# A change to a kernel

A Trainium2 kernel in raw Bass. Each change is traced through the code before it is run; then its result is given, and at the end why.

## The inputs

From the reference program:

~~~python
kernel_name = 'mk_vit_tower_d2_tok_img1024_r4_3e6fa6'
~~~

The reference program's inputs, by name, type and shape:

~~~text
x: float32 [16, 3, 112, 112]
L0_tok_W: float32 [256, 768]
L0_attn_Wq: float32 [256, 256]
L0_attn_Wk: float32 [256, 256]
L0_attn_Wv: float32 [256, 256]
L0_attn_Wb: float32 [256, 4]
L0_attn_conv_q: float32 [4, 256]
L0_attn_conv_k: float32 [4, 256]
L0_attn_conv_v: float32 [4, 256]
L0_attn_g_rms: float32 [64]
L0_attn_Wo: float32 [256, 256]
L0_attn_ln_g: float32 [256]
L0_attn_ln_b: float32 [256]
L0_ffn_wr: float32 [256, 8]
L0_ffn_br: float32 [8]
L0_ffn_w1: float32 [8, 256, 1024]
L0_ffn_b1: float32 [8, 1024]
L0_ffn_w2: float32 [8, 1024, 256]
L0_ffn_b2: float32 [8, 256]
L1_attn_norm_in_w: float32 [256]
L1_attn_conv_w: float32 [256, 1, 4]
L1_attn_conv_b: float32 [256]
L1_attn_q_w: float32 [256, 1024]
L1_attn_k_w: float32 [256, 1024]
L1_attn_v_w: float32 [256, 1024]
L1_attn_out_w: float32 [1024, 256]
L1_attn_alpha_w: float32 [256, 1024]
L1_attn_alpha_b: float32 [1024]
L1_attn_beta_w: float32 [256, 16]
L1_attn_beta_b: float32 [16]
L1_attn_head_norm_w: float32 [16, 64]
L1_attn_u1_w: float32 [256, 64]
L1_attn_u1_b: float32 [64]
L1_attn_u2_w: float32 [64, 256]
L1_attn_u2_b: float32 [256]
L1_attn_ff_norm_w: float32 [256]
L1_attn_ff_w1: float32 [256, 1024]
L1_attn_ff_w3: float32 [256, 1024]
L1_attn_ff_w2: float32 [1024, 256]
L1_ffn_w1: float32 [1024, 256]
L1_ffn_b1: float32 [1024]
L1_ffn_w2: float32 [256, 1024]
L1_ffn_b2: float32 [256]
~~~

## The kernel

This version passes the check below. Parts that the changes do not touch are left out, as marked.

~~~python
import concourse.bass as bass
from concourse import mybir
from contextlib import ExitStack
F32 = mybir.dt.float32
BF16 = mybir.dt.bfloat16
I32 = mybir.dt.int32
E4M3 = mybir.dt.float8e4
E5M10 = mybir.dt.float16
ALU = mybir.AluOpType
ACT = mybir.ActivationFunctionType
AX = mybir.AxisListType
P = 128
B, T, TP = 16, 49, 64
D, KT = 256, 2
BP, HB = B // 2, B // 2
HN = HB * T
PATCH, PK = 768, 6
E, FF, FT = 8, 1024, 8
# ... lines 19 to 24 stand in the diff
PAR, _at = {}, 0
for _name, _n in (("convq", 8), ("convk", 8), ("convv", 8), ("g_rms", 1), ("ln_g", 2), ("ln_b", 2),
                  ("norm_in", 2), ("conv_w", 8), ("conv_b", 2), ("alpha_b", 8), ("head_norm", 8),
# ... lines 28 to 31 left out
CON, _at = {}, 0
for _name, _n in (("mean", P), ("pick", 62), ("ident", P), ("tie", E), ("eps5", 1), ("eps6", 1),
                  ("ones", P), ("upto_rows", P), ("valid", 1), ("first", 1), ("second", 1), ("pad_rows", B // 2), ("sizes", 7), ("tiles", 14)):
    CON[_name] = (_at, _n)
# ... lines 36 to 42 stand in the diff
def tower(nc, patches, tok_w, qkv0_w, wo0, small_w, moe_w1, moe_w2, moe_b1, moe_b2, rows, params, consts, masks,
          qka_w, v_w, out_w, u2_w, ff_w13, ff_w2, ffn_w1, ffn_w2, out):
    ctx = ExitStack()
    with ctx:
        def sb(name, cols, dt=F32):
            return ctx.enter_context(nc.sbuf_tensor(name, [P, cols], dt))
        def sem(name):
            return ctx.enter_context(nc.semaphore(name))
# ... lines 51 to 53 left out
        small = sb("small", 2 * (4 + 8 + 16 + 64))
# ... lines 55 to 58 left out
        Y = sb("Y", KT * B * TP)[:, :].rearrange("p (k b t) -> p k b t", k=KT, b=B)
        work = sb("work", 4 * B * TP)
        WK = work[:, :].rearrange("p (s b t) -> p s b t", s=4, b=B)
        XC, SQ = WK[:, 0:2], WK[:, 2:4]
        sd = sb("sd", 2 * HN)[:, :].rearrange("p (n b t) -> p n b t", n=2, b=HB)
        ss = sb("ss", B * TP)[:, :].rearrange("p (b t) -> p b t", b=B)
        sys_cols = sb("sys_cols", 2 * 2 * 2 * BL)[:, :].rearrange("p (k c t) -> p k c t", k=2, c=2)
        root = sb("root", 2 * P)
# ... lines 67 to 77 left out
        def at(off, n):
            assert off + n <= AR, (off, n)
            return arena[:, off:off + n]
        PS = ctx.enter_context(nc.psum_tensor("PS", [P, 8, 512], F32))
        def bank(i, p=slice(0, P)):
            return PS[p, i, 0:HN].rearrange("p (b t) -> p b t", b=HB)
        def c(name):
            return con[:, CON[name][0]:CON[name][0] + CON[name][1]]
        def mask(name):
            return msk[:, MASK[name][0]:MASK[name][0] + MASK[name][1]]
        def pcol(name, j=0, p=slice(0, P)):
            return par[p, PAR[name][0] + j:PAR[name][0] + j + 1]
        def half(x, n, t0=0):
            if len(x.shape) == 3:
                return x[:, HB * n:HB * n + HB, t0:t0 + T]
            return x[:, :, HB * n:HB * n + HB, t0:t0 + T]
        def over(x, k):
            return x.unsqueeze(1).broadcast_to([x.shape[0], k] + list(x.shape[1:]))
# ... lines 96 to 123 left out
        MW1 = [w[:, 0:2048].rearrange("p (k n) -> p k n", k=KT) for w in MW]
        MW2 = [w[:, 2048:4096].rearrange("p (f n) -> p f n", f=FT) for w in MW]
# ... lines 126 to 133 stand in the diff
        NS1, TS1, TX1 = at(S0, BL * 4 * BL), at(S0 + 2500, BL * 4 * BL), at(S0 + 5000, BL * P)
        U1 = at(S0 + 8200, H1 * BP * T).rearrange("p (h b t) -> p h b t", h=H1, b=BP)
# ... lines 136 to 147 stand in the diff
        FW13 = at(S0, KT * 2 * 1024).rearrange("p (k c n) -> p k c n", k=KT, c=2)
        FW2 = at(S0 + 4096, FT * D).rearrange("p (f n) -> p f n", f=FT)
# ... lines 150 to 163 left out
        zeroed = sem("zeroed")
        fill_ready = sem("fill_ready")
        def spin(n, i):
            for _ in range(n):
                nc.tensor.matmul(PS[:, i, 0:2 * P], fill[:, 0:P], fill, start=True, stop=True)
# ... lines 169 to 229 left out
        class Delta:
# ... lines 231 to 259 left out
            def pool(self, pool):
# ... lines 261 to 265 left out
                for g in range(self.NGO):
# ... lines 267 to 271 left out
                    for k in range(2):
                        nc.gpsimd.tensor_tensor(
                            self.TX[:, t, :, k * BL:(k + 1) * BL], self.TS[:, t, :, k * BL:(k + 1) * BL],
                            sys_cols[0:self.S, 1, :, k * BL + t.start:k * BL + t.stop].rearrange("p c t -> p t c")
                            .unsqueeze(3).broadcast_to([self.S, n, 2, BL]), ALU.mult).then_inc(self.s["scaled"], 1)
                for h in range(self.nh):
                    self.wait(pool, "z_kept", h + 1)
                    w = self.W[:, :, h * DH:(h + 1) * DH]
                    nc.gpsimd.tensor_tensor(w, w, self.ZT[h % 2], ALU.subtract).then_inc(self.s["w_kept"], 1)
            @property
# ... lines 282 to 291 stand in the diff
                        self.wait(pe, "lengths", self.n_lengths)
                        nc.tensor.transpose(PS[0:self.S, 5, 0:P], beta_k[:, 0:self.S], c("ident"))
                        nc.tensor.transpose(PS[0:self.S, 5, P:2 * P], inv_k[:, 0:self.S], c("ident")) \
# ... lines 295 to 301 left out
            def dve_solve(self, dve):
                S = self.S
# ... lines 304 to 352 left out
            def pe_out(self, pe):
                S = self.S
# ... lines 355 to 364 left out
            def act_roots(self, act):
                S = self.S
# ... lines 367 to 374 stand in the diff
                self.wait(act, "turned_in", self.NGI)
                nc.scalar.activation(self.Am, self.Am, ACT.Copy, scale=c("first")).then_inc(self.s["a_masked"], 1)
# ... lines 377 to 387 left out
            def part(self, cc, n=T):
                return slice(TP * cc, TP * cc + n)
            def kept(self, eng, what, h):
# ... lines 391 to 446 left out
                def project(f):
                    self.wait(pe, "y_kept", 2 * (f + 1))
                    for u in range(4):
                        m = nc.tensor.matmul(bank(4 + u), self.OW[:, f, (u // 2) * P:(u // 2 + 1) * P],
                                             half(self.OT[:, f], u % 2), start=(f == 0), stop=(f == n - 1))
                    m.then_inc(self.s["proj_mm"], 1)
# ... lines 453 to 546 left out
        qk_sq, qk_sum, qk_done = [sem("qk0_" + x) for x in ("squared", "summed", "kept")]
# ... lines 548 to 557 left out
        gathered = [sem(f"answers_gathered{i}") for i in range(BP // 2)]
        stored = [sem(f"answers_stored{i}") for i in range(2)]
        xs_loaded = [sem(f"rows_loaded{i}") for i in range(3)]
        xt_mm, xt_kept, up_mm, gelu, down_mm, y_kept, y_turned, moe_res = [
            sem("moe_" + x) for x in ("rows_turned", "rows_kept", "up", "gelu", "down", "kept",
                                      "turned", "res")]
        ln_d = Norm(H, X, "eps5")
# ... lines 565 to 573 stand in the diff
        ow_kept = sem("ow_kept")
        rms_ff = Norm(X, None, "eps6", center=False)
        rff = sem("rms_ff_out")
        ff_mm, ff_silu, ff_g, ff_down, ff_res = [sem("ff_" + x) for x in ("mm", "silu", "gated", "down", "res")]
        ln_e = Norm(H, X, "eps5")
        wq_kept, bq_step, l_mm, l_quant, l_down, l_kept, fin = [
# ... lines 580 to 608 stand in the diff
            return nc.vector.tensor_copy(sc[:, 4], PS[:, 5, 0:BP * E].rearrange("p (b e) -> p b e", b=BP))
# ... lines 610 to 653 left out
        def _(sp):
# ... lines 655 to 683 left out
            for j in range(NT):
                sp.wait_ge(y_kept, j + 1)
                sp.dma_start(answers[j * P:(j + 1) * P, :], YS[:, j % 2]).then_inc(stored[j % 2], 16)
                if j + 3 < NT:
                    sp.wait_ge(xt_mm, j + 1)
                    load_rows(j + 3)
                if j + NW < NT:
# ... lines 691 to 697 stand in the diff
            sp.dma_start(FW13, ff_w13).then_inc(loads["ff13"], 16)
            sp.dma_start(FW2, ff_w2).then_inc(loads["ff2"], 16)
            sp.dma_start(LW1, ffn_w1).then_inc(loads["ffn1"], 16)
            sp.dma_start(LW2, ffn_w2).then_inc(loads["ffn2"], 16)
# ... lines 702 to 708 left out
        def _(pool):
            nc.gpsimd.memset(ZR, 0.0).then_inc(zeroed, 1)
            for x in (CV, KQ, VF):
                nc.gpsimd.memset(x, 0.0).then_inc(zeroed, 1)
            for x in (X, Y, ss, A0, PT0):
# ... lines 714 to 720 stand in the diff
            for b in range(BP):
# ... lines 722 to 726 left out
            for b in range(BP):
                pool.indirect_dma_start(YG[:, b], None, answers,
# ... lines 729 to 780 stand in the diff
            act.wait_ge(loads["consts"], 96)
            for u in range(4):
                act.wait_ge(tok_mm, u + 1)
                nc.scalar.activation(half(H[:, u // 2], u % 2), bank(u), ACT.Copy).then_inc(tok_kept, 1)
            ln_a.act(act)
            act.wait_ge(zeroed, 2)
# ... lines 787 to 810 left out
            for j in range(NT):
# ... lines 812 to 814 left out
                for f in range(FT):
                    if f % 4 == 0:
                        act.wait_ge(up_mm, 2 * j + f // 4 + 1)
                    nc.scalar.activation(G[:, j % 2, f], PS[:, 4 + 2 * (j % 2) + f // 4, (f % 4) * P:(f % 4 + 1) * P],
                                         ACT.Gelu, bias=MB1[j % NW][:, f:f + 1]).then_inc(gelu, 1)
            ln_d.act(act)
            rms_in.act(act, wait_on(Norm.s["done"], ln_d.vc + 2))
            for k in range(KT):
                act.wait_ge(conv1, 4 * (k + 1))
# ... lines 824 to 848 stand in the diff
                nc.scalar.activation(sd[0:DH, n], bank(5 + n, slice(0, DH)), ACT.Silu,
                                     bias=pcol("u1_b", 0, slice(0, DH))).then_inc(gate_act, 1)
            for u in range(4):
                act.wait_ge(gate_mm, 3 + u)
                nc.scalar.activation(half(Y[:, u // 2], u % 2), bank(7), ACT.Sigmoid,
                                     bias=pcol("u2_b", u // 2)).then_inc(gate_act, 1)
# ... lines 855 to 865 left out
            for f in range(FT):
# ... lines 867 to 869 left out
                nc.scalar.activation(HQ[:, f % 4].rearrange("p (n x) -> p n x", n=2),
                                     PS[:, 4 + 2 * (f % 2):6 + 2 * (f % 2), 0:HN], ACT.Relu,
                                     bias=pcol("ffn_b1", f), saturate=False).then_inc(l_quant, 1)
            act.wait_ge(bq_step, 2)
            for v in range(4):
                k, n = v // 2, v % 2
                act.wait_ge(l_down, FT + v)
                nc.scalar.activation(YQ[:, k, HB * n:HB * n + HB], bank(v), ACT.Identity,
                                     bias=pcol("ffn_b2", k)).then_inc(l_kept, 1)
        @block.tensor
        def _(pe):
# ... lines 881 to 902 left out
            pe.wait_ge(zeroed, 9)
            for b in range(BP):
                for k in range(KT):
                    m = nc.tensor.matmul(PS[:, 0, b * H0:(b + 1) * H0],
                                         X[:, k, 2 * b:2 * b + 2].rearrange("p b t -> p (b t)"), wb0[:, k],
# ... lines 908 to 919 stand in the diff
                if b >= 4:
                    pe.wait_ge(v0_kept, b - 3)
                for k in range(KT):
# ... lines 923 to 929 stand in the diff
                if u >= 2:
                    pe.wait_ge(pairs0_kept, 2 * (u - 1))
                for hd in range(2):
# ... lines 933 to 973 left out
                    m = nc.tensor.transpose(PS[:, j % 2, k * P:(k + 1) * P], XS[:, j % 3, k * P:(k + 1) * P], c("ident"))
# ... lines 975 to 1011 left out
                    m = nc.tensor.transpose(PS[:, 4 + b % 4, k * P:(k + 1) * P], YG[:, b, k * P:(k + 1) * P], c("ident"))
# ... lines 1013 to 1017 left out
            for b in range(BP):
                for k in range(KT):
                    m = nc.tensor.matmul(PS[:, 0, b * H1:(b + 1) * H1],
# ... lines 1021 to 1087 stand in the diff
                if u >= 4:
                    pe.wait_ge(v1_kept, u - 3)
                for k in range(KT):
                    m = nc.tensor.matmul(PS[:, 4 + u % 4, :], Y[:, k, 2 * b:2 * b + 2].rearrange("p b t -> p (b t)"),
# ... lines 1092 to 1109 stand in the diff
                for k in range(KT):
                    m = nc.tensor.matmul(bank(5 + n, slice(0, DH)), u1[:, k], half(X[:, k], n),
# ... lines 1112 to 1173 left out
        def _(dve):
# ... lines 1175 to 1177 left out
            dve.wait_ge(zeroed, 9)
            ln_a.dve(dve)
            taps = ("convq", "convk", "convv")
            dst0 = [KQ[:, 0, 1], KQ[:, 1, 1], KQ[:, 0, 0], KQ[:, 1, 0], VF[:, 0], VF[:, 1]]
# ... lines 1182 to 1190 stand in the diff
                nc.vector.tensor_tensor(W0[:, b].rearrange("p (h v) -> p h v", h=H0),
                                        PS[:, b % 4, 0:D].rearrange("p (h v) -> p h v", h=H0),
                                        bt.broadcast_to([P, H0, DH]), ALU.mult).then_inc(v0_kept, 1)
            for u in range(4):
                g, q_ = u // 2, u % 2
                dve.wait_ge(pairs0_mm, u + 1)
                src = PS[:, 2 * (u % 2):2 * (u % 2) + 2, 0:8 * T].rearrange("p h (b c t) -> p h b c t", b=4, c=2)
# ... lines 1198 to 1240 left out
            for n in range(2):
                rms_in.dve_invert(dve, n)
                for k in range(KT):
                    nc.vector.scalar_tensor_tensor(XP1[:, k, HB * n:HB * n + HB, 3:52], half(X[:, k], n),
                                                   pcol("norm_in", k), sd[:, n], ALU.mult, ALU.mult).then_inc(cvw, 1)
            dve.wait_ge(cvw, 5)
            for k in range(KT):
                conv(dve, Y[:, k, :, 0:T], XP1[:, k], "conv_w", TAPS * k, pcol("conv_b", k), conv1, 4 * k)
            dve.wait_ge(b1_mm, 1)
            nc.vector.tensor_tensor(beta_tok[:, :].rearrange("p (h b) -> p h b", h=H1),
# ... lines 1251 to 1257 stand in the diff
                bt = beta_tok[:, :].rearrange("p (h b) -> p h b", h=H1)[:, 8 * n:8 * n + 8, b:b + 1]
# ... lines 1259 to 1322 stand in the diff
            for u in range(4):
                k, n = u // 2, u % 2
                nc.vector.tensor_tensor(half(Y[:, k], n), half(Y[:, k], n), bank(4 + u), ALU.mult).then_inc(ow_kept, 1)
# ... lines 1326 to 1333 left out
            for f in range(FT):
                for n in range(2):
                    dve.wait_ge(ff_silu, 2 * f + n + 1)
                    g_ = G1[:, f % 3, n * HN:(n + 1) * HN]
# ... lines 1338 to 1364 left out
def _constants(np):
# ... lines 1366 to 1385 left out
    def mput(name, f, toks):
        for i in range(T):
            for s, t in enumerate(toks):
                m[i, MASK[name][0] + s] = m[TP + i, MASK[name][0] + s] = f(i, t)
# ... lines 1390 to 1398 stand in the diff
    import concourse.bacc as bacc
# ... lines 1400 to 1414 left out
    small = np.concatenate([_tiles(np, a[k], KT).reshape(P, -1) for k in
# ... lines 1416 to 1446 left out
~~~

## The check

Each version is built for the chip and then run in the instruction-level simulator with its race detector on. The run must end, and the outputs must be finite and agree with the reference within bounds. A version can fail by a data race, a semaphore race, a deadlock, NaN or inf, wrong values, a read of memory that it has not written, or a refusal by the build. The simulator fills memory that was never written with NaN and refuses most reads of bytes that still belong to an earlier tile. The race detector takes semaphore waits and drains, with what follows from them, as order. Queue order serves between TensorE's matmuls and transposes, except in the row-tile case below; on another engine it does not order a compute instruction's write after an earlier compute instruction's read, whatever the distance. It also counts as data races, when nothing orders them, two engines on one PSUM bank and 32-partition quadrant, reads included; two matmuls from different row tiles of one tiling mode into one bank and quadrant; and two Pool instructions in which different Q7 cores both read or both write the same 16 partitions, the cores being counted from each operand's start partition. A wait on an engine's compute instruction covers its earlier compute instructions. Most reads of SBUF or PSUM bytes last written under another tensor's name are refused, padding included.

## Change 1, to the kernel above

~~~diff
--- before.py
+++ after.py
@@ -19,6 +19,7 @@
 H0, H1, DH = 4, 16, 64
 TAPS = 4
 LEVELS = (1, 2, 4, 8, 16, 32)
+LAG = 3
 NT = 14
 BL = 25
 NSLOT = 24
@@ -36,7 +37,7 @@
     _at += _n
 NCON = _at
 MASK, _at = {}, 0
-for _name, _n in [("strict", T), ("upto", T), ("diag", T)] + [(f"level{h}", NSLOT) for h in LEVELS]:
+for _name, _n in [("strict", T), ("upto", T), ("diag", T)] + [(f"level{h}", NSLOT) for h in LEVELS[:4]]:
     MASK[_name] = (_at, _n)
     _at += _n
 NMASK = _at
@@ -126,8 +127,8 @@
         MB1 = [at(18592 + 8 * i, 8) for i in range(NW)]
         MB2 = [at(18592 + 8 * NW + D * i, D) for i in range(NW)]
         ZR = at(24608, NT * D)
-        A1 = at(0, H1 * BP * T).rearrange("p (h b t) -> p h b t", h=H1, b=BP)
-        PT1 = at(6272, H1 * BP * T).rearrange("p (h b t) -> p h b t", h=H1, b=BP)
+        AP1 = at(0, H1 * BP * 2 * T).rearrange("p (h b c t) -> p h b c t", h=H1, b=BP, c=2)
+        A1, PT1 = AP1[:, :, :, 0], AP1[:, :, :, 1]
         W1 = at(12544, BP * H1 * DH).rearrange("p (b n) -> p b n", b=BP)
         OT1 = at(0, FT * B * T).rearrange("p (k b t) -> p k b t", k=FT, b=B)
         S0 = 12544 + 8192
@@ -136,12 +137,10 @@
         D1 = at(S0, H1 * BP * DH).rearrange("p (h b v) -> p h b v", h=H1, b=BP)
         XP1 = at(S0, KT * B * 52).rearrange("p (k b t) -> p k b t", k=KT, b=B)
         big = B * TP
-        QB = [at(S0 + i * big, big).rearrange("p (b t) -> p b t", b=B) for i in range(2)]
-        KB = [at(S0 + (2 + i) * big, big).rearrange("p (b t) -> p b t", b=B) for i in range(2)]
-        PB = [at(S0 + (4 + i) * big, big).rearrange("p (b t) -> p b t", b=B) for i in range(2)]
-        SB = at(S0 + 6 * big, big).rearrange("p (b t) -> p b t", b=B)
-        KI = [at(S0 + (7 + i) * big, big).rearrange("p (b t) -> p b t", b=B) for i in range(2)]
-        MV = [at(S0 + 9 * big + i * 768, 768).rearrange("p (b c s) -> p b c s", b=B, c=2) for i in range(2)]
+        NSET, BT = 4, B * T
+        K_SET = [at(S0 + 4 * BT * i, BT).rearrange("p (b t) -> p b t", b=B) for i in range(NSET)]
+        KQ_SET = [at(S0 + 4 * BT * i + BT, 2 * BT).rearrange("p (c b t) -> p c b t", c=2, b=B) for i in range(NSET)]
+        DECAY_SET = [at(S0 + 4 * BT * i + 3 * BT, BT).rearrange("p (b t) -> p b t", b=B) for i in range(NSET)]
         VW = at(S0 + 10752, KT * 1024).rearrange("p (k n) -> p k n", k=KT)
         OW = at(S0 + 8200 + 6272, FT * D).rearrange("p (f n) -> p f n", f=FT)
         GW = [at(S0 + 12800 + i * KT * 3 * P, KT * 3 * P).rearrange("p (k c n) -> p k c n", k=KT, c=3) for i in range(2)]
@@ -282,10 +281,9 @@
             def n_lengths(self):
                 return 4 + (self.root_add is not None)
             def pe_in(self, pe):
-                for b in range(BP):
-                    m = nc.tensor.transpose(PS[:, 4, b * 32:(b + 1) * 32],
-                                            ss[0:32, 2 * b:2 * b + 2].rearrange("p b t -> p (b t)"),
-                                            c("ident")[0:32, 0:32])
+                for m_ in range(4):
+                    m = nc.tensor.transpose(PS[:, 4, m_ * P:(m_ + 1) * P],
+                                            ss[:, 2 * m_:2 * m_ + 2].rearrange("p b t -> p (b t)"), c("ident"))
                 m.then_inc(self.s["sums_turned"], 1)
                 for g in range(self.NGI):
                     if g == 3:
@@ -367,8 +365,8 @@
                 self.wait(act, "sums_turned", 1)
                 for i in range(2):
                     nc.scalar.activation(
-                        root[:, i * S:(i + 1) * S].rearrange("p (h b) -> p b h", h=self.nh),
-                        PS[:, 4, 0:BP * 32].rearrange("p (b k h) -> p b k h", b=BP, k=2)[:, :, i, 0:self.nh],
+                        root[:, i * S:(i + 1) * S].rearrange("p (h n m) -> p n m h", h=self.nh, n=2),
+                        PS[:, 4, :].rearrange("p (m k n h) -> p k n m h", m=4, k=2, n=2)[:, i, :, :, 0:self.nh],
                         ACT.Sqrt, bias=self.root_bias).then_inc(self.s["rooted"], 1)
             def act_out(self, act):
                 S = self.S
@@ -565,9 +563,9 @@
         rms_in = Norm(X, None, "eps6", center=False)
         cvw, conv1, silu1 = sem("conv1_in"), sem("conv1"), sem("silu1")
         b1_mm, b1_added, b1_kept, v1_mm, v1_kept = sem("beta1_mm"), sem("beta1_added"), sem("beta1_kept"), sem("v1_mm"), sem("v1_kept")
-        g_mm, g_kept, g_sq, g_sum, g_norm = [sem("g_" + x) for x in ("mm", "kept", "squared", "summed", "added")]
-        lv_mm, lv_kept, lv_dec, lv_kd, lv_qd = [sem("level_" + x) for x in ("mm", "kept", "decays", "k", "q")]
-        dg_mm = sem("diagonal_mm")
+        g_mm, g_copied, g_kept, g_sum, ss_kept = [sem("g_" + x) for x in ("mm", "copied", "kept", "summed", "sums_kept")]
+        lv_mm, lv_kept, lv_act, lv_moving, lv_keys, lv_ends, lv_first = [
+            sem("level_" + x) for x in ("mm", "kept", "kept_act", "moving", "keys", "ends", "first_keys")]
         delta1 = Delta(delta0, H1, A1, PT1, W1, U1, D1, OT1, NS1, TS1, TX1, 0.0, 1e-6, 1e-6,
                        lambda j: pcol("head_norm", j), OW)
         gate_mm, gate_act = sem("gate_mm"), sem("gate_act")
@@ -580,29 +578,63 @@
             sem("ffn_" + x) for x in ("wq", "bq", "mm", "quantized", "down", "kept", "fin")]
         def wait_on(s, v):
             return lambda eng: eng.wait_ge(s, v)
-        def second_halves(h, slots, tensors):
-            if h <= 8:
-                n = 48 // (2 * h)
-                return [(slots.rearrange("p b (n i) -> p b n i", i=h),
-                         [x[:, :, 0:48].rearrange("p b (n c i) -> p b n c i", c=2, i=h)[:, :, :, 1] for x in tensors])]
+        def blocks(x, h):
+            x = x[..., 1:T]
+            d = "p c b" if len(x.shape) == 4 else "p b"
+            return x.rearrange(f"{d} (n two i) -> {d} n two i", two=2, i=h)
+        def later(x, h):
+            if h == 32:
+                return x[..., 17:T].unsqueeze(len(x.shape) - 1)
             if h == 16:
-                return [(slots[:, :, 0:16], [x[:, :, 16:32] for x in tensors]),
-                        (slots[:, :, 16:17], [x[:, :, 48:49] for x in tensors])]
-            return [(slots[:, :, 0:17], [x[:, :, 32:49] for x in tensors])]
-        def first_halves(h, tensors):
-            if h <= 8:
-                return [[x[:, :, 0:48].rearrange("p b (n c i) -> p b n c i", c=2, i=h)[:, :, :, 0] for x in tensors]]
-            if h == 16:
-                return [[x[:, :, 0:16] for x in tensors], [x[:, :, 32:48] for x in tensors]]
-            return [[x[:, :, 0:32] for x in tensors]]
+                d = "p c b" if len(x.shape) == 4 else "p b" if len(x.shape) == 3 else "p"
+                return x[..., 1:T].rearrange(f"{d} (n i) -> {d} n i", i=16)[..., 0:3:2, :]
+            return blocks(x, h)[..., 1, :]
         def slots_of(h):
-            return NSLOT if h <= 8 else 17
+            return NSLOT if h <= 8 else 32
+        def at_step(x, tau):
+            j = tau - LAG * x
+            if 0 <= j < 7 * (FT // 2):
+                return 2 * (j // 7) + x, j % 7
+            return None
+        N_STEPS = 7 * (FT // 2) + LAG
+        unit = {}
+        for _tau in range(N_STEPS):
+            for _x in range(2):
+                if at_step(_x, _tau) is not None:
+                    unit[at_step(_x, _tau)] = len(unit)
+        order = list(unit)
+        def place_of(part):
+            return {gk: i for i, gk in enumerate([gk for gk in order if part(*gk)])}
+        kept_by_dve = place_of(lambda g, k: k <= 4)
+        kept_by_act = place_of(lambda g, k: k >= 5)
+        moving_of = {}
+        for _g, _k in order:
+            if _k == 0 or 1 <= _k <= 5:
+                moving_of[_g, _k + (_k > 0)] = len(moving_of)
+        keys_of = place_of(lambda g, k: k >= 2)
+        ends_of = place_of(lambda g, k: 2 <= k <= 5)
+        def pieces(x, tau):
+            if x == 1 and tau < LAG:
+                return [(1, 2 * tau), (1, 2 * tau + 1)]
+            gk = at_step(x, tau)
+            return [(gk[0] + 2, gk[1] - 1)] if gk is not None and gk[1] and gk[0] + 2 < FT else []
+        piece = {(0, _u): _u for _u in range(6)}
+        for _tau in range(N_STEPS):
+            for _x in range(2):
+                for _p in pieces(_x, _tau):
+                    piece[_p] = len(piece)
+        summed = {}
+        for _g, _k in order:
+            if _k == 0:
+                summed[_g] = len(summed)
         def one(x):
             return x.rearrange("e p n -> (e p) n") if len(x.shape) == 3 else \
                 x.rearrange("e p k n -> (e p) k n") if len(x.shape) == 4 else x
-        def pick(k, g):
-            o = CON["pick"][0] + 30 - 16 * k - 2 * g
+        def pick(g):
+            o = CON["pick"][0] + 30 - 2 * g
             return con[:, o:o + 32]
+        def lengths_rows(cc, n):
+            return slice(32 * (2 * cc + n), 32 * (2 * cc + n) + 32)
         def rep_b(x):
             return x.unsqueeze(1).broadcast_to([P, BP, E])
         def ranks():
@@ -691,7 +723,7 @@
                     load_expert(j + NW)
             sp.dma_start(VW, v_w).then_inc(loads["v1"], 16)
             for g in range(2, FT):
-                sp.wait_ge(g_mm, 6 * (g - 1))
+                sp.wait_ge(g_mm, piece[g - 2, 5] + 1)
                 sp.dma_start(GW[g % 2], qka_w[g]).then_inc(g_loaded[g % 2], 16)
             sp.dma_start(OW, out_w).then_inc(loads["out_w"], 16)
             delta1.wait(sp, "out_mm", H1)
@@ -714,7 +746,7 @@
                 nc.gpsimd.memset(x, 0.0).then_inc(zeroed, 1)
             pool.wait_ge(proj0, 12)
             pool.wait_ge(cleared, 16)
-            pool.wait_ge(qk_sum, 2)
+            pool.wait_ge(qk_sum, 1)
             delta0.pool(pool)
             pool.wait_ge(sc_step, N_ROUTE)
             pool.wait_ge(cleared, 16)
@@ -729,52 +761,47 @@
                                         bass.IndirectOffsetOnAxis(gather_row[:, b:b + 1], 0)) \
                     .then_inc(gathered[b // 2], 16)
             pool.wait_ge(moe_res, BP)
-            for x in (A1, PT1, KI[0], KI[1]):
-                nc.gpsimd.memset(x, 0.0).then_inc(zeroed, 1)
+            nc.gpsimd.memset(at(0, H1 * BP * 2 * T), 0.0).then_inc(zeroed, 1)
+            def first_keys(g):
+                pool.wait_ge(g_kept, piece[g, 5] + 1)
+                nc.gpsimd.tensor_tensor(KQ_SET[g % NSET][:, 0], K_SET[g % NSET], DECAY_SET[g % NSET], ALU.mult) \
+                    .then_inc(lv_first, 1)
+            def older_keys(g, k):
+                h = LEVELS[k - 1]
+                q = h // 2
+                K, ends = K_SET[g % NSET], DECAY_SET[g % NSET]
+                pool.wait_ge(lv_mm, unit[g, k - 1] + 1)
+                if k == 2:
+                    pool.wait_ge(lv_first, summed[g] + 1)
+                if k >= 3:
+                    pool.wait_ge(lv_ends, ends_of[g, k - 1] + 1)
+                    pool.wait_ge(lv_keys, keys_of[g, k - 1] + 1)
+                if h == 32:
+                    nc.gpsimd.tensor_tensor(K[:, :, 0:1], K[:, :, 0:1], ends[:, :, 16:17], ALU.mult).then_inc(lv_keys, 1)
+                    return
+                n = 2 if h == 16 else 48 // h
+                kb, eb = blocks(K, q)[:, :, 0:n], blocks(ends, q)
+                older, end = kb[:, :, :, 0], eb[:, :, 0:n, 1, q - 1:q]
+                if q == 1:
+                    older, end = older[:, :, :, 0], end[:, :, :, 0]
+                else:
+                    end = end.broadcast_to([P, B, n, q])
+                nc.gpsimd.tensor_tensor(older, older, end, ALU.mult).then_inc(lv_keys, 1)
+                if k == 2:
+                    pool.wait_ge(lv_moving, moving_of[g, 0] + 1)
+                pool.wait_ge(lv_keys, keys_of[g, k] + 1)
+                e0, e1 = eb[:, :, :, 0, q - 1], eb[:, :, :, 1, q - 1]
+                nc.gpsimd.tensor_tensor(e1, e1, e0, ALU.mult).then_inc(lv_ends, 1)
             pool.wait_ge(silu1, 2)
-            for g in range(FT):
-                PBg = PB[g % 2]
-                u0 = len(LEVELS) * g
-                if g:
-                    pool.wait_ge(lv_kd, u0)
-                d0 = 11 * g
-                nc.gpsimd.memset(SB[:, :, 0:T], 1.0).then_inc(lv_dec, 1)
-                for l, h in enumerate(LEVELS):
-                    if l:
-                        pool.wait_ge(lv_kd, u0 + l)
-                        pool.wait_ge(lv_qd, u0 + l)
-                        pool.wait_ge(lv_dec, d0 + 2 * l - 1)
-                        q = h // 2
-                        n = 48 // h
-                        pv = PBg[:, :, 0:n * h].rearrange("p b (n c i) -> p b n c i", c=2, i=q)
-                        sv = SB[:, :, 0:n * h].rearrange("p b (n c i) -> p b n c i", c=2, i=q)
-                        if q == 1:
-                            nc.gpsimd.tensor_tensor(sv[:, :, :, 0, 0], sv[:, :, :, 0, 0], pv[:, :, :, 1, 0], ALU.mult) \
-                                .then_inc(lv_dec, 1)
-                        else:
-                            nc.gpsimd.tensor_tensor(sv[:, :, :, 0], sv[:, :, :, 0],
-                                                    pv[:, :, :, 1, q - 1:q].broadcast_to([P, B, n, q]),
-                                                    ALU.mult).then_inc(lv_dec, 1)
-                        pool.wait_ge(lv_dec, d0 + 2 * l)
-                        if q == 1:
-                            m = nc.gpsimd.tensor_tensor(pv[:, :, :, 1, 0], pv[:, :, :, 1, 0], pv[:, :, :, 0, 0], ALU.mult)
-                        else:
-                            m = nc.gpsimd.tensor_tensor(pv[:, :, :, 1], pv[:, :, :, 1],
-                                                        pv[:, :, :, 0, q - 1:q].broadcast_to([P, B, n, q]), ALU.mult)
-                        if h == 32:
-                            m = nc.gpsimd.tensor_tensor(PBg[:, :, 48:49], PBg[:, :, 48:49],
-                                                        PBg[:, :, 47:48], ALU.mult)
-                        m.then_inc(lv_dec, 1)
-                        pool.wait_ge(lv_dec, d0 + 2 * l + 1)
-                    else:
-                        pool.wait_ge(g_kept, 6 * (g + 1))
-                    if u0 + l >= 2:
-                        pool.wait_ge(lv_mm, 2 * (u0 + l - 1))
-                    for (o, s_) in second_halves(h, MV[l % 2][:, :, 1], (QB[g % 2], PBg)):
-                        m = nc.gpsimd.tensor_tensor(o, s_[0], s_[1], ALU.mult)
-                    m.then_inc(lv_qd, 1)
-            pool.wait_ge(lv_mm, 2 * (len(LEVELS) * FT))
-            pool.wait_ge(dg_mm, FT)
+            for tau in range(N_STEPS):
+                for x in range(2):
+                    if at_step(x, tau) is not None:
+                        g, k = at_step(x, tau)
+                        if k == 0:
+                            first_keys(g)
+                        if 1 <= k <= 5:
+                            older_keys(g, k + 1)
+            pool.wait_ge(lv_mm, len(order))
             delta1.pool(pool)
         @block.scalar
         def _(act):
@@ -824,25 +851,48 @@
                 nc.scalar.activation(Y[:, k, :, 0:T], Y[:, k, :, 0:T], ACT.Silu).then_inc(silu1, 1)
             act.wait_ge(b1_added, 1)
             nc.scalar.activation(beta_tok[:, :], beta_tok[:, :], ACT.Sigmoid).then_inc(b1_kept, 1)
-            for g in range(FT):
-                if g >= 2:
-                    act.wait_ge(lv_mm, 2 * (len(LEVELS) * (g - 1)))
-                    act.wait_ge(lv_kd, len(LEVELS) * (g - 1))
-                    act.wait_ge(lv_qd, len(LEVELS) * (g - 1))
-                    act.wait_ge(dg_mm, g - 1)
-                for u in range(6):
-                    cc, n = u // 2, u % 2
-                    dst = (QB, KB, PB)[cc][g % 2]
-                    act.wait_ge(g_mm, 6 * g + u + 1)
-                    if cc < 2:
-                        nc.scalar.activation(half(dst, n), bank(u % 4), ACT.Copy).then_inc(g_kept, 1)
-                        act.wait_ge(g_kept, 6 * g + u + 1)
-                        if g:
-                            act.wait_ge(g_sum, 2 * g)
-                        nc.scalar.activation(half(WK[:, cc], n), half(dst, n), ACT.Square).then_inc(g_sq, 1)
+            def keep_piece(g, u):
+                cc, n = u // 2, u % 2
+                dst = (KQ_SET[g % NSET][:, 1], K_SET[g % NSET], DECAY_SET[g % NSET])[cc]
+                src = bank(piece[g, u] % 3)
+                if u == 0:
+                    if g >= NSET:
+                        act.wait_ge(lv_mm, unit[g - NSET, 6] + 1)
+                    if g == NSET - 1:
+                        act.wait_ge(v1_mm, 2 * BP)
+                    if g >= 2:
+                        act.wait_ge(g_sum, summed[g - 2] + 1)
+                act.wait_ge(g_mm, piece[g, u] + 1)
+                if cc < 2:
+                    nc.scalar.activation(half(dst, n), src, ACT.Copy).then_inc(g_copied, 1)
+                    nc.scalar.activation(half(WK[:, 2 * (g % 2) + cc], n), src, ACT.Square).then_inc(g_kept, 1)
+                else:
+                    nc.scalar.activation(half(dst, n), src, ACT.Sigmoid, bias=pcol("alpha_b", g)).then_inc(g_kept, 1)
+            def keep_level(g, k):
+                pb = 4 + 2 * (g % 2)
+                act.wait_ge(lv_mm, unit[g, k] + 1)
+                src = PS[:, pb:pb + 2, :].rearrange("p h (m s) -> p h m s", s=32)
+                dst = AP1[:, 2 * g:2 * g + 2].rearrange("p h b c t -> p h (b c) t")
+                for cc in range(2):
+                    o = TP * cc
+                    if k == 6:
+                        m = nc.scalar.activation(dst[o:o + 17, :, :, 17:T], src[o:o + 17], ACT.Copy)
                     else:
-                        nc.scalar.activation(half(dst, n), bank(u % 4), ACT.Sigmoid,
-                                             bias=pcol("alpha_b", g)).then_inc(g_kept, 1)
+                        nc.scalar.activation(dst[o:o + 1, :, :, 1:17], src[o:o + 1, :, :, 0:16], ACT.Copy)
+                        m = nc.scalar.activation(dst[o:o + 33, :, :, 33:T], src[o:o + 33, :, :, 16:32], ACT.Copy)
+                m.then_inc(lv_act, 1)
+            for u in range(6):
+                keep_piece(0, u)
+            for tau in range(N_STEPS):
+                for x in range(2):
+                    if at_step(x, tau) is not None:
+                        g, k = at_step(x, tau)
+                        if k == 6:
+                            act.wait_ge(lv_act, kept_by_act[g, 5] + 1)
+                        if k >= 5:
+                            keep_level(g, k)
+                    for g, u in pieces(x, tau):
+                        keep_piece(g, u)
             delta1.act_roots(act)
             for n in range(2):
                 act.wait_ge(gate_mm, n + 1)
@@ -908,12 +958,13 @@
                                          start=(k == 0), stop=(k == KT - 1))
             m.then_inc(beta0_mm, 1)
             pe.wait_ge(proj0_kept, 12)
-            for n in range(2):
-                for j in range(4):
-                    pe.wait_ge(qk_sq, j + 1)
-                    m = nc.tensor.matmul(bank(4 + n, slice(0, 32)), pick(j // 2, j % 2), half(WK[:, j], n),
-                                         start=(j == 0), stop=(j == 3))
-                m.then_inc(qk_sum, 1)
+            pe.wait_ge(qk_sq, 4)
+            for g in range(2):
+                for cc in range(2):
+                    for n in range(2):
+                        m = nc.tensor.matmul(bank(4, lengths_rows(cc, n)), pick(g), half(WK[:, 2 * cc + g], n),
+                                             start=(g == 0), stop=(g == 1))
+            m.then_inc(qk_sum, 1)
             pe.wait_ge(silu0, 6)
             pe.wait_ge(beta0_kept, 1)
             for b in range(BP):
@@ -923,7 +974,7 @@
                     m = nc.tensor.transpose(PS[:, b % 4, k * P:(k + 1) * P],
                                             VF[:, k, 2 * b:2 * b + 2].rearrange("p b t -> p (b t)"), c("ident"))
                 m.then_inc(v0_turned, 1)
-            pe.wait_ge(qk_done, 2)
+            pe.wait_ge(qk_done, 1)
             pe.wait_ge(v0_kept, 8)
             for u in range(4):
                 g, q_ = u // 2, u % 2
@@ -1021,67 +1072,55 @@
                                          Y[:, k, 2 * b:2 * b + 2].rearrange("p b t -> p (b t)"), wb1[:, k],
                                          start=(k == 0), stop=(k == KT - 1))
             m.then_inc(b1_mm, 1)
-            def project(g, us=range(6)):
+            def project(g, u):
+                i = piece[g, u]
                 pe.wait_ge(g_loaded[g % 2], 16 * (g // 2 + 1))
-                for u in us:
-                    if g and u < 4:
-                        pe.wait_ge(g_norm, 2 * g)
-                    if u >= 4:
-                        pe.wait_ge(g_kept, 6 * g + u - 3)
-                    for k in range(KT):
-                        m = nc.tensor.matmul(bank(u % 4), GW[g % 2][:, k, u // 2], half(Y[:, k], u % 2),
-                                             start=(k == 0), stop=(k == KT - 1))
-                    m.then_inc(g_mm, 1)
-            def lengths(g, ns=range(2)):
-                pe.wait_ge(g_kept, 6 * (g + 1))
-                for n in ns:
-                    for cc in range(2):
-                        pe.wait_ge(g_sq, 4 * g + 2 * cc + n + 1)
-                        m = nc.tensor.matmul(bank(2 + n, slice(0, 32)), pick(cc, g), half(WK[:, cc], n),
-                                             start=(cc == 0), stop=(cc == 1))
-                    m.then_inc(g_sum, 1)
-            def level(g, l, between):
-                h, u = LEVELS[l], len(LEVELS) * g + l
-                ns = slots_of(h)
-                pe.wait_ge(lv_kd, u + 1)
-                pe.wait_ge(lv_qd, u + 1)
-                if u + g >= 2:
-                    pe.wait_ge(lv_kept, u + g - 1)
-                pb = 4 + 2 * ((u + g) % 2)
+                if i >= 3:
+                    pe.wait_ge(g_kept, i - 2)
+                for k in range(KT):
+                    m = nc.tensor.matmul(bank(i % 3), GW[g % 2][:, k, u // 2], half(Y[:, k], u % 2),
+                                         start=(k == 0), stop=(k == KT - 1))
+                m.then_inc(g_mm, 1)
+            def lengths(g):
+                pe.wait_ge(g_kept, piece[g, 3] + 1)
+                for cc in range(2):
+                    for n in range(2):
+                        m = nc.tensor.matmul(bank(3, lengths_rows(cc, n)), pick(g), half(WK[:, 2 * (g % 2) + cc], n),
+                                             start=(summed[g] == 0), stop=(summed[g] == FT - 1))
+                m.then_inc(g_sum, 1)
+            def small(g, k):
+                K, moving = K_SET[g % NSET], KQ_SET[g % NSET]
+                pb = 4 + 2 * (g % 2)
+                if k == 0:
+                    pe.wait_ge(g_kept, piece[g, 3] + 1)
+                    if g >= 2:
+                        pe.wait_ge(lv_act, kept_by_act[g - 2, 6] + 1)
+                elif k == 1:
+                    pe.wait_ge(lv_first, summed[g] + 1)
+                    pe.wait_ge(lv_moving, moving_of[g, 0] + 1)
+                else:
+                    pe.wait_ge(lv_moving, moving_of[g, k] + 1)
+                    pe.wait_ge(lv_keys, keys_of[g, k] + 1)
+                if 1 <= k <= 5:
+                    pe.wait_ge(lv_kept, kept_by_dve[g, k - 1] + 1)
+                if k == 6:
+                    pe.wait_ge(lv_act, kept_by_act[g, 5] + 1)
+                ns = T if k == 0 else 2 * slots_of(LEVELS[k - 1])
                 for pair in range(BP):
                     for hd in range(2):
                         r = slice(DH * hd, DH * hd + DH)
                         for b in (2 * pair, 2 * pair + 1):
-                            m = nc.tensor.matmul(
-                                PS[TP * (b % 2):TP * (b % 2) + T, pb + hd, pair * 2 * ns:(pair + 1) * 2 * ns],
-                                (KB[g % 2] if l == 0 else KI[l % 2])[r, b, 0:T], MV[l % 2][r, b, :, 0:ns],
-                                start=True, stop=True)
-                m.then_inc(lv_mm, 2)
-                for hd in range(2):
-                    if g + 1 == FT:
-                        spin(2, 0)
-                    elif between[hd] is not None:
-                        between[hd](g + 1)
-                    elif l >= 4:
-                        pe.wait_ge(g_kept, 6 * (g + 2))
-                        spin(2, 0)
-                    elif l == 1:
-                        spin(2, 3)
-            def diagonal(g):
-                u = len(LEVELS) * (g + 1) + g
-                if u >= 2:
-                    pe.wait_ge(lv_kept, u - 1)
-                pb = 4 + 2 * (u % 2)
-                for pair in range(BP):
-                    for hd in range(2):
-                        r = slice(DH * hd, DH * hd + DH)
-                        for b in (2 * pair, 2 * pair + 1):
-                            m = nc.tensor.matmul(
-                                PS[TP * (b % 2):TP * (b % 2) + T, pb + hd, pair * T:(pair + 1) * T],
-                                KB[g % 2][r, b, 0:T], QB[g % 2][r, b, 0:T], start=True, stop=True)
-                m.then_inc(dg_mm, 1)
+                            o = PS[TP * (b % 2):TP * (b % 2) + T, pb + hd, pair * ns:(pair + 1) * ns]
+                            if k == 0:
+                                v = moving[r, 1, b, :]
+                            else:
+                                v = later(moving[r, :, b], LEVELS[k - 1])
+                                o = o.rearrange("p (c n i) -> p c n i", c=2, n=v.shape[2])
+                            m = nc.tensor.matmul(o, K[r, b, :], v, start=True, stop=True)
+                m.then_inc(lv_mm, 1)
             pe.wait_ge(b1_added, 1)
-            project(0)
+            for u in range(6):
+                project(0, u)
             pe.wait_ge(loads["v1"], 16)
             for u in range(2 * BP):
                 b, n = u // 2, u % 2
@@ -1092,18 +1131,21 @@
                                          VW[:, k, n * 512:(n + 1) * 512], start=(k == 0), stop=(k == KT - 1))
                 m.then_inc(v1_mm, 1)
             pe.wait_ge(v1_kept, 2 * BP)
-            lengths(0)
-            between = ((lambda g: project(g, (0,)), lambda g: project(g, (1,))),
-                       (lambda g: project(g, (2,)), None),
-                       (lambda g: project(g, (3,)), lambda g: project(g, (4,))),
-                       (lambda g: project(g, (5,)), None),
-                       (None, lambda g: lengths(g, (0,))),
-                       (None, lambda g: lengths(g, (1,))))
-            for g in range(FT):
-                for l in range(len(LEVELS)):
-                    level(g, l, between[l])
-                diagonal(g)
-            pe.wait_ge(lv_kept, 7 * FT)
+            for tau in range(N_STEPS):
+                for x in range(2):
+                    if at_step(x, tau) is not None:
+                        g, k = at_step(x, tau)
+                        if k == 0:
+                            lengths(g)
+                        small(g, k)
+                    for g, u in pieces(x, tau):
+                        project(g, u)
+                    if not pieces(x, tau) and tau >= 7 * (FT // 2 - 1):
+                        pe.wait_ge(g_kept, len(piece))
+                        spin(4, 0)
+            pe.wait_ge(lv_kept, len(kept_by_dve))
+            pe.wait_ge(lv_act, len(kept_by_act))
+            pe.wait_ge(ss_kept, 1)
             delta1.pe_in(pe)
             delta1.wait(pe, "lengths", delta1.n_lengths + 1)
             for n in range(2):
@@ -1182,9 +1224,8 @@
             for j in range(6):
                 dve.wait_ge(proj0_kept, 2 * (j + 1))
                 conv(dve, dst0[j][:, :, 0:T], CV[:, j], taps[j // 2], TAPS * (j % 2), None, conv0, 4 * j)
-            for n in range(2):
-                dve.wait_ge(qk_sum, n + 1)
-                nc.vector.tensor_copy(half(ss[0:32], n), bank(4 + n, slice(0, 32))).then_inc(qk_done, 1)
+            dve.wait_ge(qk_sum, 1)
+            nc.vector.tensor_copy(ss[:, 0:HB, 0:T], bank(4)).then_inc(qk_done, 1)
             for b in range(BP):
                 dve.wait_ge(v0_turned, b + 1)
                 bt = beta_tok[:, 0:H0 * BP].rearrange("p (h b) -> p h b", h=H0)[:, :, b:b + 1]
@@ -1251,7 +1292,7 @@
                                     PS[:, 0, 0:P].rearrange("p (b h) -> p h b", h=H1),
                                     bb_rows.unsqueeze(2).broadcast_to([P, H1, BP]), ALU.add).then_inc(b1_added, 1)
             dve.wait_ge(b1_kept, 1)
-            dve.wait_ge(zeroed, 13)
+            dve.wait_ge(zeroed, 10)
             for u in range(2 * BP):
                 b, n = u // 2, u % 2
                 dve.wait_ge(v1_mm, u + 1)
@@ -1259,64 +1300,61 @@
                 nc.vector.tensor_tensor(W1[:, b, n * 512:(n + 1) * 512].rearrange("p (h v) -> p h v", h=8),
                                         PS[:, 4 + u % 4, :].rearrange("p (h v) -> p h v", h=8),
                                         bt.broadcast_to([P, 8, DH]), ALU.mult).then_inc(v1_kept, 1)
-            def add_lengths(g):
-                for n in range(2):
-                    dve.wait_ge(g_sum, 2 * g + n + 1)
-                    if g:
-                        dve.wait_ge(g_norm, 2 * g - 1 + n)
-                    x = half(ss[0:32], n)
-                    if g:
-                        nc.vector.tensor_tensor(x, x, bank(2 + n, slice(0, 32)), ALU.add).then_inc(g_norm, 1)
-                    else:
-                        nc.vector.tensor_copy(x, bank(2 + n, slice(0, 32))).then_inc(g_norm, 1)
-            def products(g, l):
-                h, u = LEVELS[l], len(LEVELS) * g + l
-                dve.wait_ge(lv_dec, 11 * g + 2 * l + 1)
-                if u >= 2:
-                    dve.wait_ge(lv_mm, 2 * (u - 1))
-                if l == 0:
-                    dve.wait_ge(g_kept, 6 * (g + 1))
-                else:
-                    for s_ in first_halves(h, (KI[l % 2], KB[g % 2], SB)):
-                        nc.vector.tensor_tensor(s_[0], s_[1], s_[2], ALU.mult)
-                for (o, s_) in second_halves(h, MV[l % 2][:, :, 0], (KB[g % 2], PB[g % 2])):
-                    m = nc.vector.tensor_tensor(o, s_[0], s_[1], ALU.mult)
-                m.then_inc(lv_kd, 1)
-            def keep_level(g, l):
-                h, u = LEVELS[l], len(LEVELS) * g + l
-                ns = slots_of(h)
-                dve.wait_ge(lv_mm, 2 * (u + 1))
-                if u + g:
-                    dve.wait_ge(lv_kept, u + g)
-                pb = 4 + 2 * ((u + g) % 2)
-                for cc, dst in enumerate((A1, PT1)):
-                    for hd in range(2):
-                        src = PS[:, pb + hd, 0:8 * 2 * ns].rearrange("p (b c s) -> p b c s", b=BP, c=2)[:, :, cc]
-                        mk = mask(f"level{h}").unsqueeze(1).broadcast_to([P, BP, NSLOT])
-                        d = dst[:, 2 * g + hd]
-                        for (o, s_), (mo, _) in zip(second_halves(h, src, (d,)), second_halves(h, mk, (d,))):
-                            m = nc.vector.copy_predicated(s_[0], mo, o)
-                m.then_inc(lv_kept, 1)
             def keep_diagonal(g):
-                u = len(LEVELS) * (g + 1) + g
-                dve.wait_ge(dg_mm, g + 1)
-                dve.wait_ge(lv_kept, u)
-                pb = 4 + 2 * (u % 2)
+                pb = 4 + 2 * (g % 2)
+                dve.wait_ge(lv_mm, unit[g, 0] + 1)
                 src = PS[:, pb:pb + 2, 0:HN].rearrange("p h (b t) -> p h b t", b=BP)
                 mk = mask("diag").unsqueeze(1).unsqueeze(1).broadcast_to([P, 2, BP, T])
                 nc.vector.copy_predicated(PT1[:, 2 * g:2 * g + 2], mk, src).then_inc(lv_kept, 1)
-            add_lengths(0)
-            products(0, 0)
-            for g in range(FT):
-                for l in range(len(LEVELS)):
-                    if l + 1 < len(LEVELS):
-                        products(g, l + 1)
-                    elif g + 1 < FT:
-                        products(g + 1, 0)
-                    keep_level(g, l)
-                if g + 1 < FT:
-                    add_lengths(g + 1)
-                keep_diagonal(g)
+            def keep_level(g, k):
+                pb, h = 4 + 2 * (g % 2), LEVELS[k - 1]
+                dve.wait_ge(lv_mm, unit[g, k] + 1)
+                for hd in range(2):
+                    src = PS[:, pb + hd, 0:16 * NSLOT].rearrange("p (m n i) -> p m n i", m=16, i=h)
+                    mk = mask(f"level{h}").rearrange("p (n i) -> p n i", i=h).unsqueeze(1).broadcast_to([P, 16, NSLOT // h, h])
+                    dst = blocks(AP1[:, 2 * g + hd].rearrange("p b c t -> p (b c) t"), h)[:, :, :, 1]
+                    m = nc.vector.copy_predicated(dst, mk, src)
+                m.then_inc(lv_kept, 1)
+            def first_queries(g):
+                dve.wait_ge(g_kept, piece[g, 5] + 1)
+                q_ = KQ_SET[g % NSET][:, 1]
+                nc.vector.tensor_tensor(q_, q_, DECAY_SET[g % NSET], ALU.mult).then_inc(lv_moving, 1)
+            def later_moving(g, k):
+                h = LEVELS[k - 1]
+                q = h // 2
+                moving, ends = KQ_SET[g % NSET], DECAY_SET[g % NSET]
+                dve.wait_ge(lv_mm, unit[g, k - 1] + 1)
+                if k >= 3:
+                    dve.wait_ge(lv_ends, ends_of[g, k - 1] + 1)
+                if h == 32:
+                    v = moving[:, :, :, 33:T].rearrange("p c b i -> p (c b) i")
+                    end = over(ends[:, :, 32:33].broadcast_to([P, B, 16]), 2)
+                    v = v.rearrange("p (c b) i -> p c b i", c=2)
+                elif q == 1:
+                    v = blocks(moving, 1)[:, :, :, :, 1, 0]
+                    end = over(blocks(ends, 1)[:, :, :, 0, 0], 2)
+                else:
+                    for cc in range(2):
+                        v = blocks(moving[:, cc], q)[:, :, :, 1]
+                        end = blocks(ends, q)[:, :, :, 0, q - 1:q].broadcast_to([P, B, 48 // h, q])
+                        m = nc.vector.tensor_tensor(v, v, end, ALU.mult)
+                    m.then_inc(lv_moving, 1)
+                    return
+                nc.vector.tensor_tensor(v, v, end, ALU.mult).then_inc(lv_moving, 1)
+            for tau in range(N_STEPS):
+                for x in range(2):
+                    if at_step(x, tau) is None:
+                        continue
+                    g, k = at_step(x, tau)
+                    if k == 0:
+                        keep_diagonal(g)
+                        first_queries(g)
+                    elif k <= 4:
+                        keep_level(g, k)
+                    if 1 <= k <= 5:
+                        later_moving(g, k + 1)
+            dve.wait_ge(g_sum, FT)
+            nc.vector.tensor_copy(ss[:, 0:HB, 0:T], bank(3)).then_inc(ss_kept, 1)
             delta1.dve_solve(dve)
             delta1.dve_apply(dve)
             delta1.wait(dve, "proj_mm", H1 // 2)
@@ -1390,9 +1428,9 @@
     mput("strict", lambda i, t: i < t, range(T))
     mput("upto", lambda i, t: i <= t, range(T))
     mput("diag", lambda i, t: i == t, range(T))
-    for h in LEVELS:
-        toks = [t for t in range(48 if h <= 8 else T) if t // h % 2]
-        mput(f"level{h}", lambda i, t: i // (2 * h) == t // (2 * h) and i // h % 2 == 0, toks)
+    for h in LEVELS[:4]:
+        toks = [t for t in range(1, T) if (t - 1) // h % 2]
+        mput(f"level{h}", lambda i, t: i > 0 and (i - 1) // (2 * h) == (t - 1) // (2 * h) and (i - 1) // h % 2 == 0, toks)
     return c, m
 def kernel(**inputs):
     import numpy as np
~~~

### Trace

1. Hunks in order.
   - `LAG = 3`; masks only for `LEVELS[:4]`.
   - A1/PT1 become interleaved views of `AP1`, arena 0..12543.
   - Four sets (K, KQ, DECAY) replace QB/KB/PB/SB/KI/MV.
   - `pe_in`/`act_roots` turn four 128-row blocks of `ss`, bank 4.
   - New semaphores: g_copied, ss_kept, lv_act, lv_moving, lv_keys, lv_ends, lv_first.
   - Schedule tables `unit`, `piece`, `moving_of`, `keys_of`, `ends_of`, `summed`, over `N_STEPS`.
   - sp reloads GW by `piece`; Pool clears AP1 in one memset, then makes keys and ends.
   - Act keeps pieces and levels k>=5; PE runs units, lengths (bank 3), pieces (banks 0-2) and spin (bank 0).
   - DVE keeps k<=4 and makes moving operands; `zeroed` 13 becomes 10; masks shift by one token.

2. Space. BT = 784, one set is 3136 columns, S0 = 20736. The sets end at 33280. GW starts at 33536, so it is clear. VW is 31488..33535 and set 3 is 30144..33279: does Act overwrite VW under the V1 matmuls? `if g == NSET - 1: act.wait_ge(v1_mm, 2 * BP)` comes at u = 0, before any write to set 3. AP1 is 16*8*2*49 = 12544, ending where W1 starts. The leftover uses of A1/PT1 in Delta are left out.

3. Lengths. Row 32*(2cc+n)+head of `ss`, eight batches wide. The transpose of batches 2m, 2m+1 puts row r at column 128m + r, and `(m k n h)` with k = cc reads it. The pair is 4n+m, matching `(h n m)`. In bank 3 the first summed g clears each quadrant separately, since the four outputs start at 0, 32, 64 and 96. PSUM bits are per bank and quadrant, as the Trainium skill's PSUM page says, so the four groups do not clear one another. The sum stays correct over eight g.

4. Decay arithmetic. k=0 reads raw q: `keep_diagonal` waits `unit[g, 0] + 1` before `first_queries` writes. h=1: key 1 raw, moving token 2 carries a2. h=2: K1 *= a2, moving 2 *= a1, then e1 holds a1a2. h=16 uses key 0 for queries 1..16 and keys 17..32 for 33..48. The copy of rows 0..32 into 33:T puts unfinished values in rows 0..16, which k=6 overwrites after `lv_act`. h=32 multiplies key 0 by ends[16] and moving 33..48 by ends[32]. The values are consistent.

5. Shapes. For h<=8 a pair takes 48 columns, 8 pairs 384, matching 16*NSLOT. For h>=16 it is 64 and 512, one bank. `later` on moving[r,:,b] gives (c,n,i): n=2,i=16 at h=16 and n=1,i=32 at h=32. Row tile 0 writes bank pb and row tile 64 bank pb+1, so row tiles do not share a bank.

6. Ordering on Pool and DVE. Could Pool change `ends` under a DVE read? DVE reads odd multiples of q; e1 writes even multiples, at this level and later, so the bytes are disjoint. At k=2 the overlap with `first_queries` is covered by `pool.wait_ge(lv_moving, moving_of[g, 0] + 1)`. Pool's write of e1 after its own read of `end` waits for `keys_of[g, k] + 1`. K is changed only after `lv_mm` of unit k-1. DVE's successive predicated writes are ordered through PE: unit k waits for lv_kept of k-1.

7. Set reuse. `keep_piece(4,0)` waits for unit (0,6), which itself followed lv_moving and lv_keys of (0,6), so all users are done. WK slot reuse waits `summed[g - 2] + 1`. `zeroed` is 9 earlier plus one memset = 10, matching DVE's wait.

8. Piece order. Pieces 0..5 are g=0. At tau 0, x=1 adds (1,0),(1,1); tau 1 gives (2,0), then (1,2),(1,3); tau 2 gives (2,1),(1,4),(1,5). x=1 starts g=1 at tau 3. PE waits for g_kept i-2 before reusing bank i%3, and Act issues pieces in the same order, one g_kept each. The first trips run. A middle trip: tau 7, x=0 is (2,0), with g=2 complete at tau 6; its banks wait for `kept_by_act[0, 6] + 1`, which Act gave at tau 6. That also runs.

9. Last trips and the spin. `if not pieces(x, tau) and tau >= 7 * (FT // 2 - 1):` with FT=8 starts at tau 21. How many pieces has PE issued then? len(piece) = 8*6 = 48. At tau 21, x=0, at_step gives j=21, so (6,0); `gk[1]` is 0 and pieces is []. PE therefore executes `pe.wait_ge(g_kept, len(piece))`, a wait for 48.
   x=1 lags by 3: tau 18 is (5,1) → piece (7,0), tau 19 → (7,1), tau 20 → (7,2). tau 21 has j=18, (5,4) → (7,3); tau 22 → (7,4); tau 23 → (7,5). All three stand behind the x=0 wait in PE's queue. Issued so far: g 0..6 = 42, plus 3 = 45.

10. Can g_kept reach 48 another way? Its only increments are in `keep_piece`, one per call: on the Square for cc<2, on the Sigmoid otherwise. Act's keep_piece(7,3) first does `act.wait_ge(g_mm, piece[7, 3] + 1)`, i.e. 46, and g_mm rises only in PE's `project`, also once per piece. PE waits for Act and Act waits for PE; g_kept stops at 45. DVE and Pool stop later at units PE never issues.

11. Weighing. No race or illegal operand showed on the printed lines before tau 21, apart from hidden Delta uses of the strided A1/PT1. The cycle in steps 9 and 10 holds on every schedule, because it follows from PE's program order and Act's wait on `g_mm`. The forecast is a deadlock with PE held on g_kept >= 48 at tau 21.

Verdict before the run: it deadlocks (chance of passing: 3 in 100).

### Result

The version deadlocked.

~~~text
DeadlockException: Deadlock detected!
simulate(): machine quiescent with 22 timeline(s) still parked — deadlock:
  core 0 I-1448: parked on SemWait { wait: SyncWait { sync_type: semaphore, id: 209, ant_name: Some("g_mm"), wait_mode: sem_ge_imm, wait_value: Some(46), wait_reg: None }, receive_overhead_ns: 8 }
  core 0 I-491: parked on SemWait { wait: SyncWait { sync_type: semaphore, id: 148, ant_name: Some("delta_out_mm"), wait_mode: sem_ge_imm, wait_value: Some(20), wait_reg: None }, receive_overhead_ns: 0 }
  core 0 I-5143: parked on SemWait { wait: SyncWait { sync_type: semaphore, id: 211, ant_name: Some("g_kept"), wait_mode: sem_ge_imm, wait_value: Some(48), wait_reg: None }, receive_overhead_ns: 29 }
[cut]
~~~

## Trying a fix

Steps 9 and 10 found this fault: `g_kept` 48 is the PE wait ahead of `spin`, and `g_mm` 46 is Act's wait for piece (7,3). `delta_out_mm` 20 is downstream, in SP. The guard must start `LAG` ticks later, after x=1 has issued its last piece.

~~~diff
--- before.py
+++ after.py
@@ -1141,5 +1141,5 @@
                     for g, u in pieces(x, tau):
                         project(g, u)
-                    if not pieces(x, tau) and tau >= 7 * (FT // 2 - 1):
+                    if not pieces(x, tau) and tau >= 7 * (FT // 2 - 1) + LAG:
                         pe.wait_ge(g_kept, len(piece))
                         spin(4, 0)
~~~

Piece (7,5) is issued at tau 23, so at tau 24 all 48 projections precede the wait, and Act can reach `g_kept` 48 from units already issued. Keeping the full count also protects bank 0 from `spin`. No space or semaphore total changes. The remaining risk is a fault hidden behind the deadlock, chiefly in the left-out `Delta` code reading the strided `A1` and `PT1` or the new `ss` layout, or a race not yet reported. Chance of passing: 77 in 100.

The patched version passed the check.

The patched version passed, so PE gets past the guard and nothing hidden behind it fails the check; the patched version was not run on a chip. The patch cures the fault and adds no order. It gives up the filler matmuls of x = 0 at tau 21 to 23, which a wait on the pieces issued so far could have kept. That "`delta_out_mm` 20 is downstream, in SP" leans on the left-out `Delta.wait`, so it is only likely.

## Why change 1 failed

The rule comes from the code: an engine's queue runs in order, so a wait must not stand in front of the only work that can satisfy it, here directly or through Act. Before the change, `level` reached `pe.wait_ge(g_kept, 6 * (g + 2))` only at l >= 4, after `project` had issued all six pieces of g + 1. A chip would hang too (not run), since the Trainium skill's page on debugging hangs lists unsatisfiable semaphore waits as a cause.

The trace in hindsight. The forecast was right. Steps 9 and 10 decided it.

Step 6 is false in "DVE reads odd multiples of q": at h = 32, q is 16 and DVE reads `ends[:, :, 32:33]`, which is 2 × 16. It does no harm, because Pool writes no ends at k = 6 and DVE waits for `ends_of[g, 5] + 1`.

Steps 2 and 11 leave Delta's left-out uses of A1 and PT1 open. The failing run did not finish the levels that precede `delta1`; the patched version passes with those views unchanged, which settles that doubt for the check.

To carry over. When a wait on a count, such as a filler's, is added inside a schedule of staggered streams, list what each stream still has to issue at the first step where the wait is reached, and check that no work needed to reach that count, directly or through another engine, stands behind the wait on the same queue.
